# A change to a kernel

A Trainium2 kernel in raw Bass. Each change is traced through the code before it is run; then its result is given, and at the end why.

## The inputs

From the reference program:

~~~python
kernel_name = 'mk_conv_seq_d1_conv_nchw256_3f3193'
_drawn_inputs = setup_inputs
def setup_inputs(seed: int = 0):
    np.random.seed(seed)
    _w = jnp.asarray
    def _rec_inputs():
        import jax
        import jax.numpy as jnp
        _gk = jax.random.key(seed)
        x = -0.0002023 + 1 * jax.random.normal(jax.random.fold_in(_gk, 1), (32, 256, 28, 28), jnp.float32)
        return x
    x = _rec_inputs()
    def _L0_conv_setup():
        import jax, jax.numpy as jnp
        import numpy as np
        KH = KW = 9
        PAD = KH // 2
        NUM_LEVELS = 2
        ANG_LEVELS = 6
        FACBASE = 2
        NBINS = NUM_LEVELS * ANG_LEVELS
        BH, BW = (4, 3)
        EPS = 1e-05
        DN = ('NCHW', 'OIHW', 'NCHW')
        def _logpolar_masks():
            masks = np.zeros((NBINS, 1, KH, KW), np.float32)
            cy, cx = (KH // 2, KW // 2)
            two_pi = 2.0 * np.pi
            for i in range(KH):
                for j in range(KW):
                    dy, dx = (i - cy, j - cx)
                    r = np.hypot(dy, dx)
                    if r < 1.0:
                        continue
                    lev = int(np.floor(np.log(r) / np.log(FACBASE)))
                    lev = min(max(lev, 0), NUM_LEVELS - 1)
                    th = np.arctan2(dy, dx) % two_pi
                    ang = min(int(th / (two_pi / ANG_LEVELS)), ANG_LEVELS - 1)
                    masks[lev * ANG_LEVELS + ang, 0, i, j] = 1.0
            cnt = masks.sum(axis=(1, 2, 3), keepdims=True)
            return masks / np.maximum(cnt, 1.0)
        _MASKS = _logpolar_masks()
        def log_pooling(x):
            B, C, H, W = x.shape
            k = jnp.asarray(_MASKS, dtype=x.dtype)
            y = jax.lax.conv_general_dilated(x.reshape(B * C, 1, H, W), k, (1, 1), [(PAD, PAD), (PAD, PAD)], dimension_numbers=DN)
            y = y.reshape(B, C, BH, BW, H, W)
            y = y.transpose(0, 1, 4, 2, 5, 3)
            return y.reshape(B, C, BH * H, BW * W)
        key = jax.random.key(seed)
        ks = jax.random.split(key, 4)
        B, C, H, W = (32, 256, 28, 28)
        return {'x': jax.random.normal(ks[0], (B, C, H, W), jnp.float32), 'w_conv1': jax.random.normal(ks[1], (C, C, BH, BW), jnp.float32) * 0.02, 'w_center': jax.random.normal(ks[2], (C, C, 1, 1), jnp.float32) * 0.05, 'b_center': jax.random.normal(ks[3], (C,), jnp.float32) * 0.01, 'gamma': jnp.ones((C,), jnp.float32), 'beta': jnp.zeros((C,), jnp.float32)}
    _L0_conv_all = _L0_conv_setup()
    _L0_conv_in = {k: v for k, v in _L0_conv_all.items() if k in ('w_conv1', 'w_center', 'b_center', 'gamma', 'beta', )}
    del _L0_conv_all
    return {
        "x": x,
        "L0_conv_w_conv1": _L0_conv_in["w_conv1"],
        "L0_conv_w_center": _L0_conv_in["w_center"],
        "L0_conv_b_center": _L0_conv_in["b_center"],
        "L0_conv_gamma": _L0_conv_in["gamma"],
        "L0_conv_beta": _L0_conv_in["beta"],
    }
def setup_inputs(seed=0):
    import zlib
    import numpy as np
    out = dict(_drawn_inputs(seed))
    spreads = {'L0_conv_gamma': (1.0, 0.2), 'L0_conv_beta': (0.0, 0.1)}
    factors = {}
    for name, (base, spread) in spreads.items():
        noise = np.random.default_rng([zlib.crc32(name.encode()), seed]).standard_normal(out[name].shape)
        drawn = base * np.exp(spread * noise) if base else spread * noise
        out[name] = jnp.asarray(drawn.astype(out[name].dtype))
    for name, factor in factors.items():
        out[name] = (out[name] * factor).astype(out[name].dtype)
    return out
~~~

## The kernel

This version passes the check below.

~~~python
from contextlib import ExitStack
import concourse.bass as bass
import numpy as np
from concourse import mybir
def conv_bn_relu_program(nc, x, x_wide, w_raw, w_side, b_center, gamma, beta, out, y_dram):
    F32 = mybir.dt.float32
    F32R = mybir.dt.float32r
    ALU = mybir.AluOpType
    ACT = mybir.ActivationFunctionType
    AXIS_X = mybir.AxisListType.X
    IMAGES, P, CH, W, H = x.shape
    EDGE, RIM = 2, 4
    TALL_PITCH = H + 2 * RIM
    CHANNELS = P * CH
    HW = H * W
    U = W // 2
    HALF = U * H
    EPS = 1e-5
    SHORTER = HALF - U
    TALL = H + 2
    RAW_A, RAW_C, RAW_D, RAW_F, RAW_MID, RAW_OUTER = 0, 1, 2, 3, 4, 7
    RAW = 13
    TAP_M1, TAP_M2, TAP_C, TAP_D, TAP_F, TAP_A, TAP_OUTER = 0, 3, 6, 7, 8, 9, 10
    TAPS = 16
    INNER_TAPS = TAP_OUTER
    GROUPS = [(TAP_M1, TAP_C, None, 0.25), (TAP_C, TAP_D, RAW_C, 1.0), (TAP_D, TAP_F, RAW_D, 0.5),
              (TAP_F, TAP_A, RAW_F, -1.0), (TAP_A, TAP_OUTER, RAW_A, -0.5),
              (TAP_OUTER, TAP_OUTER + 2, RAW_OUTER, 1.0 / 14),
              (TAP_OUTER + 2, TAPS, RAW_OUTER + 2, 1.0 / 11)]
    M_GROUP, INNER_GROUPS, FIRST_OUTER_GROUP = 1, 5, 6
    PAIRS = 3
    PAIR_PLACES = [[(1, 0), (0, 0)], [(1, 0), (0, 0)], [(0, 2), (0, 0)]]
    PAIR_SHAPE = [(U - 1, H), (U - 1, H), (U, H - 2)]
    HALF_PLANE = (U - 1) * H
    assert HALF_PLANE == U * (H - 2)
    PAIR = 4 * HALF_PLANE
    ROW3_H, ROW3V_H = H + 4, H + 5
    EDGES = 4
    ROW3_AT, ROW3V_AT = 3, 2
    ROW2_H = ENDS_H = TALL_PITCH
    X_PAD = (W + 2) * H
    BANK = 512
    MBANK = 2 * CH
    ctx = ExitStack()
    with ctx:
        def sb(name, size, dt=F32):
            return ctx.enter_context(nc.sbuf_tensor(name, [P, size], dt))
        def sem(name):
            return ctx.enter_context(nc.semaphore(name))
        def view(buf, first, *dims):
            whole = buf[:, :]
            return bass.AP(whole.tensor, whole.offset + first, [list(whole.ap[0]), *map(list, dims)])
        start_of, end_of, used = {}, {}, [0]
        with ExitStack() as phase1:
            def reused(name, size, dt=F32):
                size = -(-size // 8) * 8
                start_of[name] = used[0]
                used[0] += size
                end_of[name] = used[0]
                return phase1.enter_context(nc.sbuf_tensor(name, [P, size], dt))
            w_stage = reused("w_stage", CH * RAW * CHANNELS)
            spare = reused("spare", 10 * CH * HW - CH * RAW * CHANNELS)
            w_first = reused("w_first", 2 * INNER_TAPS * CHANNELS, F32R)
            w_first_outer = reused("w_first_outer", 2 * (TAPS - INNER_TAPS) * CHANNELS, F32R)
            d03 = reused("d03", ROW3_H * (W + 3) + EDGES)
            row2 = reused("row2", (W + 3) * ROW2_H)
            ends = reused("ends", W * ENDS_H)
            INNER = 6 * HALF
            inner_split = reused("inner_split", 2 * INNER, F32R)
            w_inner = reused("w_inner", 2 * INNER_TAPS * CHANNELS, F32R)
            pooled_split = reused("pooled_split", PAIRS * 2 * PAIR, F32R)
            w_outer = reused("w_outer", 2 * (TAPS - INNER_TAPS) * CHANNELS, F32R)
        PLACE = CH * HW
        PART = 16 * PLACE
        assert PART <= start_of["inner_split"]
        phase2 = sb("phase2", PART)
        phase2_rest = sb("phase2_rest", used[0] - PART)
        def reused_view(first, *dims):
            if first < PART:
                return view(phase2, first, *dims)
            return view(phase2_rest, first - PART, *dims)
        x_pad = sb("x_pad", CH * X_PAD + 2 * H)
        y_stage = sb("y_stage", CH * HW)
        unread = sb("unread", HW)
        D1, D2, VD, SD = 0, HALF, 2 * HALF, 4 * HALF
        INNER_LOW = start_of["inner_split"] + INNER
        POOLED_LOW = start_of["pooled_split"] + PAIR
        def row3(first, *dims):
            return view(d03, ROW3_AT + first, *dims)
        def row3v(first, *dims):
            return reused_view(start_of["pooled_split"] + ROW3V_AT + first, *dims)
        def d_edges():
            return view(d03, 0, (TALL, 2 * U), (TALL - 1, 2))
        def row3v_edges():
            return row3v(-ROW3V_AT, (ROW3V_H, W + 3), (1, EDGES))
        def w_part(c, lo, tap):
            if tap < INNER_TAPS:
                return (w_first, w_inner)[c], (lo * INNER_TAPS + tap) * CHANNELS
            return (w_first_outer, w_outer)[c], (lo * (TAPS - INNER_TAPS) + tap - INNER_TAPS) * CHANNELS
        def w_sums(c, first, n):
            return view((y_stage, spare)[c], first * CHANNELS, (1, n * CHANNELS))
        LAST = IMAGES - 1
        PLACES = used[0] // PLACE
        SLOTS = 1 + PLACES // 2
        assert IMAGES % SLOTS == 0
        ROUNDS = IMAGES // SLOTS
        def places_within(name):
            return end_of[name] // PLACE
        AFTER_STAGE = places_within("spare")
        AFTER_FIRST_INNER = places_within("w_first")
        AFTER_FIRST = places_within("w_first_outer")
        AFTER_SUMS = places_within("ends")
        AFTER_INNER = places_within("w_inner")
        AFTER_PAIR = (start_of["pooled_split"] + 2 * 2 * PAIR) // PLACE
        ALL_PLACES = 2 * (SLOTS - 1)
        def tail_image(round_, d):
            turn = SLOTS * round_ + d
            return {0: LAST, 1: LAST - 1, LAST: 0}.get(turn, turn - 1)
        def y_place(image, first, *dims):
            if isinstance(image, int) and image == LAST - 1:
                return view(phase2, first, *dims)
            return view(y_stage, first, *dims)
        def y_slot(d):
            return y_stage[:, :] if d == 0 else reused_view(2 * (d - 1) * PLACE, (1, PLACE))
        def x_slot(d, o):
            if d == 0:
                return view(x_pad, o * X_PAD + 2 * H, (1, HW))
            return reused_view((2 * d - 1) * PLACE + o * HW, (1, HW))
        def x_slot_whole(d):
            if d == 0:
                return view(x_pad, 2 * H, (X_PAD, CH), (1, HW))
            return reused_view((2 * d - 1) * PLACE, (HW, CH), (1, HW))
        minus_pivot = sb("minus_pivot", CH)
        sums = sb("sums", 2 * CH * IMAGES)
        totals = sb("totals", 2 * CH)
        square = sb("square", CH)
        mean = sb("mean", CH)
        bias = sb("bias", CH)
        gam = sb("gam", CH)
        bet = sb("bet", CH)
        var = sb("var", CH)
        std = sb("std", CH)
        rstd = sb("rstd", CH)
        newton = sb("newton", CH)
        bn_scale = sb("bn_scale", CH)
        bn_shift = sb("bn_shift", CH)
        acc = ctx.enter_context(nc.psum_tensor("acc", [P, 8 * BANK], F32))
        params_loaded = sem("params_loaded")
        w_loaded = [[sem(f"w_loaded{c}{part}") for part in range(2)] for c in range(CH)]
        w_plus_ready = sem("w_plus_ready")
        w_sums_ready = sem("w_sums_ready")
        w_moved = sem("w_moved")
        w_hi_ready = sem("w_hi_ready")
        w_lo_ready = sem("w_lo_ready")
        zeroed = sem("zeroed")
        warmed_up = sem("warmed_up")
        x_loaded = [sem(f"x_loaded{c}") for c in range(CH)]
        d_ready = sem("d_ready")
        v_ready = sem("v_ready")
        inner_hi_ready = sem("inner_hi_ready")
        inner_lo_ready = sem("inner_lo_ready")
        row2_begun = sem("row2_begun")
        row2_ready = sem("row2_ready")
        ends_begun = sem("ends_begun")
        sum_turns = sem("sum_turns")
        row3_ready = sem("row3_ready")
        row3v_ready = sem("row3v_ready")
        box4_ready = sem("box4_ready")
        box3_ready = sem("box3_ready")
        ends_ready = sem("ends_ready")
        pooled_ready = sem("pooled_ready")
        pooled_hi_ready = sem("pooled_hi_ready")
        pooled_lo_ready = sem("pooled_lo_ready")
        m_done = sem("m_done")
        inner_done = sem("inner_done")
        pooled_done = sem("pooled_done")
        m_copied = sem("m_copied")
        middle_summed = sem("middle_summed")
        middle_taken = sem("middle_taken")
        y_ready = sem("y_ready")
        y_saved = sem("y_saved")
        pivot_ready = sem("pivot_ready")
        y_measured = sem("y_measured")
        bn_chain = sem("bn_chain")
        var_ready = sem("var_ready")
        std_ready = sem("std_ready")
        bn_ready = sem("bn_ready")
        tail_loaded = [sem(f"tail_loaded{d}") for d in range(SLOTS)]
        tail_x_loaded = [sem(f"tail_x_loaded{d}") for d in range(SLOTS)]
        scaled = sem("scaled")
        relu_done = sem("relu_done")
        stored = [sem(f"stored{d}") for d in range(SLOTS)]
        WARM_UP = 70
        KINDS = 2
        MOMENTS = KINDS * CH
        FREE = 1
        def wait_from_one(engine, semaphore, count):
            if isinstance(count, int) and count <= 0:
                return
            engine.wait_ge(semaphore, count)
        block = ctx.enter_context(nc.Block())
        ZEROED = 9
        @block.gpsimd
        def _(pool):
            n = 0
            for edge in (std[:, :], pooled_split[:, 2 * PAIR:2 * PAIR + HALF], row2[:, :], ends[:, :],
                         x_pad[:, 0:2 * H], x_pad[:, X_PAD:X_PAD + 2 * H], x_pad[:, CH * X_PAD:], d_edges(), row3v_edges()):
                if edge.dtype == F32R:
                    edge = edge.bitcast(F32)
                nc.gpsimd.memset(edge, 0.0).then_inc(zeroed, 1)
                n += 1
            assert n == ZEROED
            def add_from(image, c, buf, first_column, n_columns):
                return pool.dma_start(view(buf, 0, (1, n_columns * TALL_PITCH)),
                                      x_wide[bass.ds(image, 1), :, c, bass.ds(
                                          (first_column + EDGE) * TALL_PITCH, n_columns * TALL_PITCH)]
                                      .rearrange("n p f -> p (n f)"), accum_op=ALU.add)
            def wait_first(semaphore, count):
                pool.wait_ge(semaphore, count)
                nc.gpsimd.sem_inc(sum_turns, 1)
            def image_sums(image):
                for c in range(CH):
                    s = CH * image + c
                    wait_first(row2_begun, s + 1)
                    add_from(image, c, row2, -1, W + 3).then_inc(row2_ready, 16)
                    wait_first(ends_begun, s + 1)
                    add_from(image, c, ends, 2, W).then_inc(ends_ready, 16)
                    if isinstance(image, int) and c == 0:
                        sum_weights()
            def sum_weights():
                parts = [w_side[:, k, :] for k in range(3)]
                parts += 2 * [w_raw[:, 1, RAW_MID:RAW_MID + 3, :].rearrange("p k o -> p (k o)")]
                pool.dma_start(w_sums(1, 0, 3), parts[0]).then_inc(w_plus_ready, 16)
                for k in range(1, len(parts)):
                    wait_first(w_plus_ready, 16 * k)
                    pool.dma_start(w_sums(1, 0, 3), parts[k], accum_op=ALU.add).then_inc(w_plus_ready, 16)
            image_sums(0)
            with pool.Fori(1, IMAGES) as image:
                image_sums(image)
            for round_ in range(1, ROUNDS):
                for d in range(SLOTS):
                    pool.wait_ge(stored[d], 16 * round_)
                    pool.dma_start(x_slot_whole(d), x[tail_image(round_, d)].rearrange("p c w h -> p c (w h)"))\
                        .then_inc(tail_x_loaded[d], 16)
        @block.sync
        def _(sp):
            def load_x(image, c):
                sp.dma_start(view(x_pad, c * X_PAD + 2 * H, (1, HW)),
                             x[bass.ds(image, 1), :, c].rearrange("n p w h -> p (n w h)"))\
                    .then_inc(x_loaded[c], 16)
            def load_weights(c, part):
                first, end = ((0, RAW_OUTER), (RAW_OUTER, RAW))[part]
                sp.dma_start(view(w_stage, (c * RAW + first) * CHANNELS, (1, (end - first) * CHANNELS)),
                             w_raw[:, c, first:end, :].rearrange("p k o -> p (k o)"))\
                    .then_inc(w_loaded[c][part], 16)
            def image_steps(image, first=False, last=False):
                for c in range(CH):
                    if not last:
                        sp.wait_ge(row3_ready, CH * image + c + 1)
                        sp.wait_ge(v_ready, CH * image + c + 1)
                        sp.wait_ge(ends_begun, CH * image + c + 1)
                        load_x(image + 1, c)
                    if c == 0 and not first and not last:
                        sp.wait_ge(y_ready, CH * image + FREE)
                        sp.dma_start(y_dram[bass.ds(image - 1, 1)].rearrange("n p f -> p (n f)"),
                                     y_stage[:, :]).then_inc(y_saved, 16)
            def load_tail_y(round_, d):
                sp.dma_start(y_slot(d), y_dram[tail_image(round_, d)]).then_inc(tail_loaded[d], 16)
            def load_tail_x(round_, d):
                sp.dma_start(x_slot_whole(d), x[tail_image(round_, d)].rearrange("p c w h -> p c (w h)"))\
                    .then_inc(tail_loaded[d], 16)
            def load_places(first, end):
                for k in range(max(first, 1), min(end, ALL_PLACES)):
                    (load_tail_x if k % 2 else load_tail_y)(0, 1 + k // 2)
            load_x(0, 0)
            load_weights(0, 0)
            sp.wait_ge(row2_ready, 16)
            load_weights(0, 1)
            load_x(0, 1)
            load_weights(1, 0)
            load_weights(1, 1)
            for dst, src in ((bias, b_center), (gam, gamma), (bet, beta)):
                sp.dma_start(dst[:, :], src).then_inc(params_loaded, 16)
            image_steps(0, first=True)
            with sp.Fori(1, LAST - 2) as image:
                image_steps(image)
            image_steps(LAST - 2)
            sp.wait_ge(w_lo_ready, CH * len(GROUPS))
            sp.wait_ge(y_saved, 16 * (LAST - 3))
            load_places(1, 2)
            image_steps(LAST - 1)
            load_places(2, 9)
            image_steps(LAST, last=True)
            sp.wait_ge(y_saved, 16 * (LAST - 1))
            load_places(9, AFTER_STAGE)
            sp.wait_ge(inner_done, CH * IMAGES - 1)
            load_places(AFTER_STAGE, AFTER_FIRST_INNER)
            sp.wait_ge(pooled_done, PAIRS * (CH * IMAGES - 1))
            load_places(AFTER_FIRST_INNER, AFTER_FIRST)
            sp.wait_ge(inner_lo_ready, 2 * CH * IMAGES)
            sp.wait_ge(pooled_ready, PAIRS * CH * IMAGES)
            load_places(AFTER_FIRST, AFTER_SUMS)
            sp.wait_ge(inner_done, CH * IMAGES)
            load_places(AFTER_SUMS, AFTER_INNER)
            sp.wait_ge(pooled_done, PAIRS * CH * IMAGES - 1)
            load_places(AFTER_INNER, AFTER_PAIR)
            sp.wait_ge(pooled_done, PAIRS * CH * IMAGES)
            load_places(AFTER_PAIR, ALL_PLACES)
            for round_ in range(1, ROUNDS):
                for d in range(SLOTS):
                    sp.wait_ge(stored[d], 16 * round_)
                    load_tail_y(round_, d)
            for d in range(SLOTS):
                sp.wait_ge(stored[d], 16 * ROUNDS)
        @block.scalar
        def _(act):
            def split_weights(c, groups):
                for g in groups:
                    a, b, raw, factor = GROUPS[g]
                    if raw is None:
                        act.wait_ge(w_sums_ready, c + 1)
                        source = w_sums(c, 0, b - a)
                    else:
                        act.wait_ge(w_loaded[c][raw >= RAW_OUTER], 16)
                        source = view(w_stage, (c * RAW + raw) * CHANNELS, (1, (b - a) * CHANNELS))
                    dst, at = w_part(c, 0, a)
                    nc.scalar.activation(view(dst, at, (1, (b - a) * CHANNELS)), source, ACT.Copy,
                                         scale=factor).then_inc(w_hi_ready, 1)
            def split_inner(s):
                act.wait_ge(v_ready, s + 1)
                nc.scalar.activation(view(inner_split, 0, (1, SD)), reused_view(INNER_LOW, (1, SD)), ACT.Copy)\
                    .then_inc(inner_hi_ready, 1)
                nc.scalar.activation(view(inner_split, SD, (HALF, 2), (H, U), (1, H)),
                                     view(d03, 2, (U * TALL - 2, 2), (TALL, U), (1, H)), ACT.Copy)\
                    .then_inc(inner_hi_ready, 1)
            def begin_sum(image, c, buf, n_columns, begun):
                act.wait_ge(x_loaded[c], 16 * (image + 1))
                nc.scalar.activation(view(buf, RIM, (TALL_PITCH, n_columns), (1, H)),
                                     view(x_pad, c * X_PAD, (H, n_columns), (1, H)), ACT.Copy).then_inc(begun, 1)
            def begin_row2(image, c):
                begin_sum(image, c, row2, W + 3, row2_begun)
            def begin_ends(image, c):
                begin_sum(image, c, ends, W, ends_begun)
            def split_pooled(s, j):
                act.wait_ge(pooled_ready, PAIRS * s + j + 1)
                nc.scalar.activation(view(pooled_split, 2 * j * PAIR, (1, PAIR)),
                                     reused_view(POOLED_LOW + 2 * j * PAIR, (1, PAIR)), ACT.Copy)\
                    .then_inc(pooled_hi_ready, 1)
            def copy_middle(image):
                act.wait_ge(m_done, image + 1)
                wait_from_one(act, y_measured, MOMENTS * image)
                if isinstance(image, int) and image == LAST:
                    act.wait_ge(y_saved, 16 * (LAST - 1))
                else:
                    wait_from_one(act, y_saved, 16 * image)
                if isinstance(image, int) and image == 0:
                    act.wait_ge(w_lo_ready, CH * len(GROUPS))
                for m in range(2):
                    nc.scalar.activation(y_place(image, m * H, (HW, CH), (2 * H, U), (1, H)),
                                         view(acc, (MBANK + CH * m) * BANK, (BANK, CH), (1, U), (U, H)), ACT.Copy)\
                        .then_inc(m_copied, 1)
            def make_pivot():
                for o in range(CH):
                    act.wait_ge(y_ready, o + 1 + FREE)
                    wait_from_one(act, pivot_ready, o)
                    nc.scalar.activation(unread[:, :], view(y_stage, o * HW, (1, HW)), ACT.Identity,
                                         scale=-1.0 / HW, accum_out=minus_pivot[:, o:o + 1])\
                        .then_inc(pivot_ready, 1)
            def measure(image, o):
                act.wait_ge(y_ready, CH * image + o + 1 + FREE)
                act.wait_ge(pivot_ready, CH)
                for kind, function in enumerate((ACT.Identity, ACT.Square)):
                    wait_from_one(act, y_measured, MOMENTS * image + KINDS * o + kind)
                    nc.scalar.activation(unread[:, :], y_place(image, o * HW, (1, HW)), function,
                                         bias=minus_pivot[:, o:o + 1],
                                         accum_out=sums[:, bass.ds((kind * CH + o) * IMAGES + image, 1)])\
                        .then_inc(y_measured, 1)
            def image_steps(image, first=False, second=False, last=False):
                for c in range(CH):
                    s = CH * image + c
                    if c == 0 and not first:
                        copy_middle(image - 1)
                    split_inner(s)
                    if c == 1 and not first:
                        measure(image - 1, 1)
                    if first:
                        split_weights(c, range(len(GROUPS)))
                        act.wait_ge(warmed_up, 1)
                    following = (image, 1) if c == 0 else (image + 1, 0)
                    ended = last and c == CH - 1
                    split_pooled(s, 0)
                    act.wait_ge(pooled_ready, PAIRS * s + 2)
                    if not ended:
                        begin_row2(*following)
                    split_pooled(s, 1)
                    split_pooled(s, 2)
                    if not ended:
                        begin_ends(*following)
                    if second and c == 0:
                        make_pivot()
                    if c == 0 and not first:
                        measure(image - 1, 0)
            act.sem_inc(m_copied, FREE)
            act.wait_ge(zeroed, 1)
            nc.scalar.activation(std[:, :], std[:, :], ACT.Sqrt)
            act.wait_ge(zeroed, ZEROED)
            begin_row2(0, 0)
            begin_ends(0, 0)
            image_steps(0, first=True)
            image_steps(1, second=True)
            with act.Fori(2, LAST) as image:
                image_steps(image)
            image_steps(LAST, last=True)
            copy_middle(LAST)
            for o in range(CH):
                measure(LAST, o)
            act.wait_ge(var_ready, 1)
            nc.scalar.activation(std[:, :], var[:, :], ACT.Sqrt).then_inc(std_ready, 1)
            act.wait_ge(bn_ready, 1)
            for round_ in range(ROUNDS):
                for d in range(SLOTS):
                    turn = round_ * SLOTS + d
                    for o in range(CH):
                        act.wait_ge(scaled, CH * turn + o + 1)
                        nc.scalar.activation(x_slot(d, o), x_slot(d, o), ACT.Relu,
                                             bias=bn_shift[:, o:o + 1]).then_inc(relu_done, 1)
                    act.wait_ge(relu_done, CH * (turn + 1))
                    act.dma_start(out[tail_image(round_, d)].rearrange("p c w h -> p c (w h)"),
                                  x_slot_whole(d)).then_inc(stored[d], 16)
        @block.vector
        def _(dve):
            add = lambda out_, a, b: nc.vector.tensor_tensor(out_, a, b, ALU.add)
            sub = lambda out_, a, b: nc.vector.tensor_tensor(out_, a, b, ALU.subtract)
            chain = [0]
            def link(ins):
                chain[0] += 1
                ins.then_inc(bn_chain, 1)
                dve.wait_ge(bn_chain, chain[0])
            def transform_weights(c):
                def raw(k, n=1):
                    return view(w_stage, (c * RAW + k) * CHANNELS, (1, n * CHANNELS))
                def side(k, n=1):
                    return view(y_stage, (3 + k) * CHANNELS, (1, n * CHANNELS))
                dve.wait_ge(w_loaded[c][0], 16)
                if c == 1:
                    dve.wait_ge(w_plus_ready, 5 * 16)
                    nc.vector.scalar_tensor_tensor(out=w_sums(1, 3, 3), in0=raw(RAW_MID, 3), scalar=-4.0,
                                                   in1=w_sums(1, 0, 3), op0=ALU.mult, op1=ALU.add)\
                        .then_inc(w_sums_ready, 1)
                    return
                nc.vector.scalar_tensor_tensor(out=side(0), in0=raw(RAW_F), scalar=2.0, in1=raw(RAW_D),
                                               op0=ALU.mult, op1=ALU.add)
                add(side(1), raw(RAW_A), raw(RAW_D))
                nc.vector.scalar_tensor_tensor(out=side(2), in0=raw(RAW_C), scalar=2.0, in1=raw(RAW_A),
                                               op0=ALU.mult, op1=ALU.add).then_inc(w_moved, 1)
                dve.wait_ge(w_moved, 1)
                nc.vector.scalar_tensor_tensor(out=view(y_stage, 0, (1, 3 * CHANNELS)), in0=raw(RAW_MID, 3),
                                               scalar=2.0, in1=side(0, 3), op0=ALU.mult, op1=ALU.add)\
                    .then_inc(w_moved, 1)
                dve.wait_ge(w_moved, 2)
                nc.vector.scalar_tensor_tensor(out=side(0, 3), in0=raw(RAW_MID, 3), scalar=-2.0,
                                               in1=side(0, 3), op0=ALU.mult, op1=ALU.add)\
                    .then_inc(w_sums_ready, 1)
            def lo_of_weights(c, groups):
                for g in groups:
                    a, b, raw, factor = GROUPS[g]
                    dve.wait_ge(w_hi_ready, c * len(GROUPS) + g + 1)
                    if raw is None:
                        source = w_sums(c, 0, b - a)
                    else:
                        source = view(w_stage, (c * RAW + raw) * CHANNELS, (1, (b - a) * CHANNELS))
                    hi, hi_at = w_part(c, 0, a)
                    lo, lo_at = w_part(c, 1, a)
                    nc.vector.scalar_tensor_tensor(
                        out=view(lo, lo_at, (1, (b - a) * CHANNELS)), in0=source, scalar=factor,
                        in1=view(hi, hi_at, (1, (b - a) * CHANNELS)).bitcast(F32),
                        op0=ALU.mult, op1=ALU.subtract).then_inc(w_lo_ready, 1)
            every_other_column = (2 * H, U), (1, H)
            def take_middle(image):
                dve.wait_ge(m_copied, 2 * image + 2 + FREE)
                even, odd = (y_place(image, q * H, (HW, CH), *every_other_column) for q in range(2))
                add(even, even, odd).then_inc(middle_summed, 1)
                dve.wait_ge(middle_summed, image + 1)
                nc.vector.scalar_tensor_tensor(out=odd, in0=odd, scalar=-2.0, in1=even,
                                               op0=ALU.mult, op1=ALU.add).then_inc(middle_taken, 1)
            def take_y(image):
                dve.wait_ge(pooled_done, PAIRS * CH * (image + 1))
                dve.wait_ge(middle_taken, image + 1 + FREE)
                for o in range(CH):
                    y = y_place(image, o * HW, (H, 2), (2 * H, U), (1, H))
                    add(y, view(acc, 2 * o * BANK, (BANK, 2), (H, U), (1, H)), y).then_inc(y_ready, 1)
            def pooled_place(s, j, first, *dims):
                wait_from_one(dve, pooled_done, PAIRS * s - PAIRS + j + 1)
                return reused_view(POOLED_LOW + 2 * j * PAIR + first, *dims)
            def pooled_sums(s, j, box, box_at, box_between, box_h, other, other_at, other_between, other_h):
                u, h = PAIR_SHAPE[j]
                add(pooled_place(s, j, 0, (PAIR // 2, 2), (h, 2 * u), (1, h)),
                    box(box_at, (box_between, 2), (box_h, 2 * u), (1, h)),
                    view(other, other_at, (other_between, 2), (other_h, 2 * u), (1, h))).then_inc(pooled_ready, 1)
            def short_sum(s, m):
                u, h = PAIR_SHAPE[2]
                return add(pooled_place(s, 2, m * PAIR // 2, (HALF_PLANE, 2), (h, u), (1, h)),
                           row3(ROW3_H + 1 + 4 * m, (ROW3_H, 2), (2 * ROW3_H, u), (1, h)),
                           view(ends, RIM - 2 + 6 * m, (ENDS_H, 2), (2 * ENDS_H, u), (1, h)))
            def lo_of_pooled(s, j):
                dve.wait_ge(pooled_hi_ready, PAIRS * s + j + 1)
                sub(view(pooled_split, (2 * j + 1) * PAIR, (1, PAIR)),
                    reused_view(POOLED_LOW + 2 * j * PAIR, (1, PAIR)),
                    view(pooled_split, 2 * j * PAIR, (1, PAIR)).bitcast(F32))\
                    .then_inc(pooled_lo_ready, 1)
            def columns(c, first_column, step, n, *more):
                return view(x_pad, c * X_PAD + (first_column + 2) * H, *more, (step * H, n), (1, H))
            def differences(image, c):
                s = CH * image + c
                dve.wait_ge(x_loaded[c], 16 * (image + 1))
                wait_from_one(dve, pooled_ready, PAIRS * s)
                if not (isinstance(image, int) and s == 0):
                    nc.vector.memset(d_edges(), 0.0)
                sub(view(d03, 1, (U * TALL, 2), (TALL, U), (1, H)),
                    columns(c, -1, 2, U, (H, 2)), columns(c, 1, 2, U, (H, 2))).then_inc(d_ready, 1)
                even, odd = (view(x_pad, c * X_PAD + (q + 2) * H, *every_other_column) for q in range(2))
                wait_from_one(dve, inner_done, s)
                add(reused_view(INNER_LOW + D1, (1, U), (U, H)), even, odd)
                sub(reused_view(INNER_LOW + D2, (1, U), (U, H)), odd, even)
                dve.wait_ge(d_ready, s + 1)
                add(reused_view(INNER_LOW + VD, (HALF, 2), (H, U), (1, H)),
                    view(d03, 0, (U * TALL + 1, 2), (TALL, U), (1, H)),
                    view(d03, 1, (U * TALL + 1, 2), (TALL, U), (1, H))).then_inc(v_ready, 1)
            def lo_of_sums(s):
                dve.wait_ge(inner_hi_ready, 2 * s + 1)
                sub(view(inner_split, INNER, (1, SD)), reused_view(INNER_LOW, (1, SD)),
                    view(inner_split, 0, (1, SD)).bitcast(F32)).then_inc(inner_lo_ready, 1)
            def lo_of_shifted(s):
                dve.wait_ge(inner_hi_ready, 2 * s + 2)
                sub(view(inner_split, INNER + SD, (HALF, 2), (H, U), (1, H)),
                    view(d03, 2, (U * TALL - 2, 2), (TALL, U), (1, H)),
                    view(inner_split, SD, (HALF, 2), (H, U), (1, H)).bitcast(F32)).then_inc(inner_lo_ready, 1)
            def three_columns(image, c):
                s = CH * image + c
                dve.wait_ge(x_loaded[c], 16 * (image + 1))
                dve.wait_ge(row2_ready, 16 * (s + 1))
                wait_from_one(dve, pooled_done, PAIRS * s - PAIRS + 1)
                if not (isinstance(image, int) and s == 0):
                    nc.vector.memset(row3v_edges(), 0.0)
                dve.wait_ge(inner_lo_ready, 2 * s + 2)
                nc.vector.memset(row3(-ROW3_AT, (ROW3_H, W + 3), (1, EDGES)), 0.0)
                add(row3(1, (ROW3_H, W + 2), (1, H)), view(row2, 4, (ROW2_H, W + 2), (1, H)),
                    columns(c, 0, 1, W + 2)).then_inc(row3_ready, 1)
                dve.wait_ge(row3_ready, s + 1)
                add(row3v(2, (ROW3V_H, W + 2), (1, H + 1)), row3(0, (ROW3_H, W + 2), (1, H + 1)),
                    row3(1, (ROW3_H, W + 2), (1, H + 1))).then_inc(row3v_ready, 1)
            def boxes(s):
                dve.wait_ge(row3v_ready, s + 1)
                three = row3(1, (ROW3_H, W + 2), (1, H + 2))
                add(three, row3v(1, (ROW3V_H, W + 2), (1, H + 2)), three).then_inc(box3_ready, 1)
                dve.wait_ge(box3_ready, s + 1)
                four = row3v(0, (ROW3V_H, W + 2), (1, H + 3))
                add(four, four, row3v(2, (ROW3V_H, W + 2), (1, H + 3))).then_inc(box4_ready, 1)
            def first_sum(s):
                dve.wait_ge(box4_ready, s + 1)
                pooled_sums(s, 0, row3v, 0, 4 * ROW3V_H + 3, ROW3V_H, row2, 0, 5 * ROW2_H + 8, ROW2_H)
            def second_sum(s):
                dve.wait_ge(box3_ready, s + 1)
                pooled_sums(s, 1, row3, 4, 4 * ROW3_H - 4, ROW3_H, row2, 8, 5 * ROW2_H - 8, ROW2_H)
            def third_sum(s):
                dve.wait_ge(ends_ready, 16 * (s + 1))
                short_sum(s, 0)
                short_sum(s, 1).then_inc(pooled_ready, 1)
            def first_image():
                for c in range(CH):
                    differences(0, c)
                    transform_weights(c)
                    lo_of_sums(c)
                    lo_of_weights(c, range(INNER_GROUPS))
                    lo_of_shifted(c)
                    three_columns(0, c)
                    boxes(c)
                    first_sum(c)
                    second_sum(c)
                    lo_of_weights(c, [FIRST_OUTER_GROUP - 1])
                    lo_of_pooled(c, 0)
                    third_sum(c)
                    lo_of_weights(c, range(FIRST_OUTER_GROUP, len(GROUPS)))
                    lo_of_pooled(c, 1)
                    lo_of_pooled(c, 2)
            def image_steps(image, second=False):
                for c in range(CH):
                    s = CH * image + c
                    differences(image, c)
                    if c == 0:
                        take_middle(image - 1)
                    else:
                        lo_of_pooled(s - 1, PAIRS - 1)
                    lo_of_sums(s)
                    lo_of_shifted(s)
                    three_columns(image, c)
                    if second and c == 0:
                        take_y(image - 1)
                    boxes(s)
                    if not second and c == 0:
                        take_y(image - 1)
                    first_sum(s)
                    second_sum(s)
                    lo_of_pooled(s, 0)
                    third_sum(s)
                    lo_of_pooled(s, 1)
                    if c == CH - 1:
                        lo_of_pooled(s, PAIRS - 1)
            dve.sem_inc(y_ready, FREE)
            dve.sem_inc(middle_taken, FREE)
            dve.wait_ge(zeroed, ZEROED)
            first_image()
            image_steps(1, second=True)
            with dve.Fori(2, LAST) as image:
                image_steps(image)
            image_steps(LAST)
            take_middle(LAST)
            take_y(LAST)
            dve.wait_ge(y_measured, MOMENTS * IMAGES)
            link(nc.vector.reduce_sum(totals[:, :], view(sums, 0, (IMAGES, 2 * CH), (1, IMAGES)), AXIS_X))
            link(nc.vector.tensor_scalar(totals[:, :], totals[:, :], 1.0 / (IMAGES * HW), None, ALU.mult))
            link(nc.vector.tensor_tensor(square[:, :], totals[:, 0:CH], totals[:, 0:CH], ALU.mult))
            link(sub(var[:, :], totals[:, CH:2 * CH], square[:, :]))
            nc.vector.tensor_scalar(var[:, :], var[:, :], 0.0, EPS, ALU.max, ALU.add).then_inc(var_ready, 1)
            dve.wait_ge(params_loaded, 48)
            dve.wait_ge(pivot_ready, CH)
            link(sub(mean[:, :], totals[:, 0:CH], minus_pivot[:, :]))
            link(add(mean[:, :], mean[:, :], bias[:, :]))
            link(sub(bn_shift[:, :], bias[:, :], mean[:, :]))
            dve.wait_ge(std_ready, 1)
            link(nc.vector.reciprocal(rstd[:, :], std[:, :]))
            link(nc.vector.tensor_tensor(newton[:, :], rstd[:, :], rstd[:, :], ALU.mult))
            link(nc.vector.tensor_tensor(newton[:, :], newton[:, :], var[:, :], ALU.mult))
            link(nc.vector.tensor_scalar(newton[:, :], newton[:, :], -0.5, 1.5, ALU.mult, ALU.add))
            link(nc.vector.tensor_tensor(rstd[:, :], rstd[:, :], newton[:, :], ALU.mult))
            link(nc.vector.tensor_tensor(bn_scale[:, :], rstd[:, :], gam[:, :], ALU.mult))
            link(nc.vector.tensor_tensor(bn_shift[:, :], bn_shift[:, :], bn_scale[:, :], ALU.mult))
            add(bn_shift[:, :], bn_shift[:, :], bet[:, :]).then_inc(bn_ready, 1)
            for round_ in range(ROUNDS):
                for d in range(SLOTS):
                    wait_from_one(dve, tail_loaded[d], 16 * round_ + 32 * (d > 0) - 16 * (d == 1))
                    wait_from_one(dve, tail_x_loaded[d], 16 * round_)
                    for o in range(CH):
                        nc.vector.scalar_tensor_tensor(
                            out=x_slot(d, o), in0=y_slot(d)[:, o * HW:(o + 1) * HW],
                            scalar=bn_scale[:, o:o + 1], in1=x_slot(d, o), op0=ALU.mult, op1=ALU.add)\
                            .then_inc(scaled, 1)
        @block.tensor
        def _(pe):
            def products(c, o, tap, place, buf, hi, lo, *dims, start=False, stop=False):
                hi_w, hi_at = w_part(c, 0, tap)
                lo_w, lo_at = w_part(c, 1, tap)
                hi_w, lo_w = (view(w, at + o * P, (1, P)) for w, at in ((hi_w, hi_at), (lo_w, lo_at)))
                hi_in, lo_in = view(buf, hi, *dims), view(buf, lo, *dims)
                nc.tensor.matmul(place, hi_w, hi_in, start=start, stop=False)
                nc.tensor.matmul(place, lo_w, hi_in, start=False, stop=False)
                return nc.tensor.matmul(place, hi_w, lo_in, start=False, stop=stop)
            pe.wait_ge(zeroed, 2)
            zeros = pooled_split[:, 2 * PAIR:2 * PAIR + HALF]
            for k in range(WARM_UP):
                warm = nc.tensor.matmul(view(acc, 7 * BANK, (1, HALF)), zeros[:, 0:P], zeros,
                                        start=True, stop=True)
            warm.then_inc(warmed_up, 1)
            with pe.Fori(0, IMAGES) as image:
                for c in range(CH):
                    s = CH * image + c
                    pe.wait_ge(w_lo_ready, c * len(GROUPS) + M_GROUP)
                    pe.wait_ge(inner_lo_ready, 2 * s + 1)
                    if c == 0:
                        pe.wait_ge(m_copied, 2 * image + FREE)
                    for m, (tap, data) in enumerate(((TAP_M1, D1), (TAP_M2, D2))):
                        for o in range(CH):
                            bank = (MBANK + CH * m + o) * BANK
                            products(c, o, tap + 1, view(acc, bank, (1, HALF)),
                                     inner_split, data, INNER + data, (1, HALF), start=c == 0)
                            products(c, o, tap, view(acc, bank + U, (1, SHORTER)),
                                     inner_split, data, INNER + data, (1, SHORTER))
                            last = products(c, o, tap + 2, view(acc, bank, (1, SHORTER)),
                                            inner_split, data + U, INNER + data + U, (1, SHORTER), stop=c == CH - 1)
                    if c == CH - 1:
                        last.then_inc(m_done, 1)
                    pe.wait_ge(w_lo_ready, c * len(GROUPS) + INNER_GROUPS)
                    pe.wait_ge(inner_lo_ready, 2 * s + 2)
                    for o in range(CH):
                        if c == 0:
                            pe.wait_ge(y_ready, CH * image + FREE)
                        for q, (with_v, with_d) in enumerate(((TAP_D, TAP_C), (TAP_A, TAP_F))):
                            place = view(acc, (2 * o + q) * BANK, (1, HALF))
                            at = VD + q * HALF
                            products(c, o, with_v, place, inner_split, at, INNER + at, (1, HALF), start=c == 0)
                            at = SD + q * HALF
                            last = products(c, o, with_d, place, inner_split, at, INNER + at, (1, HALF))
                    last.then_inc(inner_done, 1)
                    for j in range(PAIRS):
                        pe.wait_ge(w_lo_ready, c * len(GROUPS) + min(FIRST_OUTER_GROUP + j, len(GROUPS)))
                        pe.wait_ge(pooled_lo_ready, PAIRS * s + j + 1)
                        u, h = PAIR_SHAPE[j]
                        for m, (u0, h0) in enumerate(PAIR_PLACES[j]):
                            for o in range(CH):
                                for q in range(2):
                                    place = view(acc, (2 * o + q) * BANK + u0 * H + h0, (H, u), (1, h))
                                    between, step = (HALF_PLANE, h) if j == 2 else (h, 2 * h)
                                    at = 2 * j * PAIR + m * PAIR // 2 + q * between
                                    last = products(c, o, TAP_OUTER + 2 * j + m, place, pooled_split, at, at + PAIR,
                                                    (step, u), (1, h), stop=c == CH - 1 and j == PAIRS - 1 and m == 1)
                        last.then_inc(pooled_done, 1)
def kernel(x, L0_conv_w_conv1, L0_conv_w_center, L0_conv_b_center, L0_conv_gamma, L0_conv_beta):
    import numpy as np
    import concourse.bacc as bacc
    from concourse import mybir
    from concourse.bass_utils import run_bass_kernel_spmd
    images, channels, height, width = x.shape
    halves = channels // 128
    w = np.asarray(L0_conv_w_conv1).reshape(channels, channels, -1).transpose(1, 2, 0)
    center = np.asarray(L0_conv_w_center).reshape(channels, channels).T[:, None, :]
    w = np.concatenate([w, center], axis=1)
    order = [0, 2, 3, 5, 4, w.shape[1] - 1, 1, 9, 6, 8, 11, 10, 7]
    by_half = np.arange(channels).reshape(128, halves).T.reshape(-1)
    w_raw = np.ascontiguousarray(w[:, order][:, :, by_half].reshape(128, halves, len(order), channels))
    a, c, d, f = (w_raw[:, 1, k] for k in range(4))
    w_side = np.stack([np.concatenate(part, axis=1) for part in ((d, d, a), (f, a, c), (f, np.zeros_like(a), c))], axis=1)
    def per_partition(v):
        return np.ascontiguousarray(np.asarray(v).reshape(128, -1))
    x_cols = np.ascontiguousarray(
        np.asarray(x).reshape(images, 128, halves, height, width).transpose(0, 1, 2, 4, 3))
    x_wide = np.pad(x_cols, ((0, 0), (0, 0), (0, 0), (2, 2), (4, 4))).reshape(images, 128, halves, -1)
    arrays = {
        "x": x_cols,
        "x_wide": x_wide,
        "w_raw": w_raw,
        "w_side": np.ascontiguousarray(w_side),
        "b_center": per_partition(L0_conv_b_center),
        "gamma": per_partition(L0_conv_gamma),
        "beta": per_partition(L0_conv_beta),
    }
    nc = bacc.Bacc("TRN2", target_bir_lowering=False, num_devices=1)
    f32 = mybir.dt.float32
    args = [nc.dram_tensor(name, a.shape, f32, kind="ExternalInput").ap() for name, a in arrays.items()]
    out = nc.dram_tensor("out", (images, 128, halves, width, height), f32, kind="ExternalOutput").ap()
    y_dram = nc.dram_tensor("y_dram", (images, 128, halves * height * width), f32, kind="Internal").ap()
    conv_bn_relu_program(nc, *args, out, y_dram)
    result = run_bass_kernel_spmd(nc, [arrays], core_ids=[0])
    got = np.asarray(result.results[0]["out"]).reshape(images, 128, halves, width, height)
    return np.ascontiguousarray(got.transpose(0, 1, 2, 4, 3)).reshape(images, channels, height, width)
~~~

## The check

Each version is built for the chip and then run in the instruction-level simulator with its race detector on. The run must end, and the outputs must be finite and agree with the reference within bounds. A version can fail by a data race, a semaphore race, a deadlock, NaN or inf, wrong values, a read of memory that it has not written, or a refusal by the build. The simulator fills memory that was never written with NaN and refuses most reads of bytes that still belong to an earlier tile.

## Change 1, to the kernel above

~~~diff
--- before.py
+++ after.py
@@ -99,6 +99,13 @@
             return (w_first_outer, w_outer)[c], (lo * (TAPS - INNER_TAPS) + tap - INNER_TAPS) * CHANNELS
         def w_sums(c, first, n):
             return view((y_stage, spare)[c], first * CHANNELS, (1, n * CHANNELS))
+        ALL_LO = len(GROUPS) + INNER_GROUPS
+        def outer_weights(g):
+            a, b = (t - INNER_TAPS for t in GROUPS[g][:2])
+            n = (1, (b - a) * CHANNELS)
+            return (view(w_outer, a * CHANNELS, n),
+                    reused_view(start_of["w_outer"] + (TAPS - INNER_TAPS + a) * CHANNELS, n),
+                    view(spare, (6 + a) * CHANNELS, n))
         LAST = IMAGES - 1
         PLACES = used[0] // PLACE
         SLOTS = 1 + PLACES // 2
@@ -152,6 +159,9 @@
         w_moved = sem("w_moved")
         w_hi_ready = sem("w_hi_ready")
         w_lo_ready = sem("w_lo_ready")
+        w_outer_hi_ready = sem("w_outer_hi_ready")
+        w_outer_begun = sem("w_outer_begun")
+        w_outer_lo_ready = [sem(f"w_outer_lo_ready{k}") for k in range(2)]
         zeroed = sem("zeroed")
         warmed_up = sem("warmed_up")
         x_loaded = [sem(f"x_loaded{c}") for c in range(CH)]
@@ -225,8 +235,8 @@
                     add_from(image, c, row2, -1, W + 3).then_inc(row2_ready, 16)
                     wait_first(ends_begun, s + 1)
                     add_from(image, c, ends, 2, W).then_inc(ends_ready, 16)
-                    if isinstance(image, int) and c == 0:
-                        sum_weights()
+                    if isinstance(image, int):
+                        (sum_weights, low_outer_weights)[c]()
             def sum_weights():
                 parts = [w_side[:, k, :] for k in range(3)]
                 parts += 2 * [w_raw[:, 1, RAW_MID:RAW_MID + 3, :].rearrange("p k o -> p (k o)")]
@@ -234,6 +244,11 @@
                 for k in range(1, len(parts)):
                     wait_first(w_plus_ready, 16 * k)
                     pool.dma_start(w_sums(1, 0, 3), parts[k], accum_op=ALU.add).then_inc(w_plus_ready, 16)
+            def low_outer_weights():
+                for g in range(INNER_GROUPS, len(GROUPS)):
+                    high, low, whole = outer_weights(g)
+                    wait_first(w_outer_begun, g - INNER_GROUPS + 1)
+                    pool.dma_start(low, whole, accum_op=ALU.add).then_inc(w_outer_lo_ready[g - INNER_GROUPS], 16)
             image_sums(0)
             with pool.Fori(1, IMAGES) as image:
                 image_sums(image)
@@ -285,7 +300,9 @@
             with sp.Fori(1, LAST - 2) as image:
                 image_steps(image)
             image_steps(LAST - 2)
-            sp.wait_ge(w_lo_ready, CH * len(GROUPS))
+            sp.wait_ge(w_lo_ready, ALL_LO)
+            for k in range(2):
+                sp.wait_ge(w_outer_lo_ready[k], 16)
             sp.wait_ge(y_saved, 16 * (LAST - 3))
             load_places(1, 2)
             image_steps(LAST - 1)
@@ -326,6 +343,15 @@
                     dst, at = w_part(c, 0, a)
                     nc.scalar.activation(view(dst, at, (1, (b - a) * CHANNELS)), source, ACT.Copy,
                                          scale=factor).then_inc(w_hi_ready, 1)
+            def begin_outer_weights(g):
+                a, b, raw, factor = GROUPS[g]
+                high, low, whole = outer_weights(g)
+                source = view(w_stage, (RAW + raw) * CHANNELS, (1, (b - a) * CHANNELS))
+                act.wait_ge(w_loaded[1][1], 16)
+                nc.scalar.activation(high, source, ACT.Copy, scale=factor).then_inc(w_outer_hi_ready, 1)
+                nc.scalar.activation(whole, source, ACT.Copy, scale=factor)
+                act.wait_ge(w_outer_hi_ready, g - INNER_GROUPS + 1)
+                nc.scalar.activation(low, high.bitcast(F32), ACT.Copy, scale=-1.0).then_inc(w_outer_begun, 1)
             def split_inner(s):
                 act.wait_ge(v_ready, s + 1)
                 nc.scalar.activation(view(inner_split, 0, (1, SD)), reused_view(INNER_LOW, (1, SD)), ACT.Copy)\
@@ -354,7 +380,7 @@
                 else:
                     wait_from_one(act, y_saved, 16 * image)
                 if isinstance(image, int) and image == 0:
-                    act.wait_ge(w_lo_ready, CH * len(GROUPS))
+                    act.wait_ge(w_lo_ready, ALL_LO)
                 for m in range(2):
                     nc.scalar.activation(y_place(image, m * H, (HW, CH), (2 * H, U), (1, H)),
                                          view(acc, (MBANK + CH * m) * BANK, (BANK, CH), (1, U), (U, H)), ACT.Copy)\
@@ -380,12 +406,16 @@
                     s = CH * image + c
                     if c == 0 and not first:
                         copy_middle(image - 1)
+                    if first and c == 1:
+                        begin_outer_weights(INNER_GROUPS)
                     split_inner(s)
                     if c == 1 and not first:
                         measure(image - 1, 1)
                     if first:
-                        split_weights(c, range(len(GROUPS)))
+                        split_weights(c, range(len(GROUPS) if c == 0 else INNER_GROUPS))
                         act.wait_ge(warmed_up, 1)
+                    if first and c == 1:
+                        begin_outer_weights(INNER_GROUPS + 1)
                     following = (image, 1) if c == 0 else (image + 1, 0)
                     ended = last and c == CH - 1
                     split_pooled(s, 0)
@@ -577,10 +607,12 @@
                     boxes(c)
                     first_sum(c)
                     second_sum(c)
-                    lo_of_weights(c, [FIRST_OUTER_GROUP - 1])
+                    if c == 0:
+                        lo_of_weights(c, [FIRST_OUTER_GROUP - 1])
                     lo_of_pooled(c, 0)
                     third_sum(c)
-                    lo_of_weights(c, range(FIRST_OUTER_GROUP, len(GROUPS)))
+                    if c == 0:
+                        lo_of_weights(c, range(FIRST_OUTER_GROUP, len(GROUPS)))
                     lo_of_pooled(c, 1)
                     lo_of_pooled(c, 2)
             def image_steps(image, second=False):
@@ -692,7 +724,10 @@
                             last = products(c, o, with_d, place, inner_split, at, INNER + at, (1, HALF))
                     last.then_inc(inner_done, 1)
                     for j in range(PAIRS):
-                        pe.wait_ge(w_lo_ready, c * len(GROUPS) + min(FIRST_OUTER_GROUP + j, len(GROUPS)))
+                        if c == 0:
+                            pe.wait_ge(w_lo_ready, min(FIRST_OUTER_GROUP + j, len(GROUPS)))
+                        elif j < 2:
+                            pe.wait_ge(w_outer_lo_ready[j], 16)
                         pe.wait_ge(pooled_lo_ready, PAIRS * s + j + 1)
                         u, h = PAIR_SHAPE[j]
                         for m, (u0, h0) in enumerate(PAIR_PLACES[j]):
~~~

### Trace

1. The hunks in order.
- `ALL_LO` = 7 + 5 = 12. `outer_weights(g)` gives `high` in `w_outer`, `low` through `reused_view` at `start_of["w_outer"]`, and `whole` in `spare`.
- New semaphores `w_outer_hi_ready`, `w_outer_begun`, `w_outer_lo_ready[0..1]`.
- Pool calls `low_outer_weights` at image 0, c = 1: two accumulating DMAs, `whole` into `low`.
- SP waits `w_lo_ready >= 12` and both `w_outer_lo_ready` before `load_places(1, 2)`.
- ACT gains `begin_outer_weights`: three activations per group.
- `copy_middle(0)` waits on `ALL_LO`.
- ACT calls `begin_outer_weights(5)` before `split_inner(1)` and `(6)` after `split_weights(1, range(5))`.
- DVE drops `lo_of_weights` of groups 5 and 6 for c = 1.
- PE waits `w_outer_lo_ready[j]` for c = 1, j < 2.

2. Shapes. TAP_OUTER = 10, TAPS = 16, CHANNELS = 256. Group 5 has a, b = 0, 2 and group 6 has 2, 6. `high` covers 0..512 and 512..1536 of `w_outer`, as `w_part(1, 0, tap)` does. `low` starts at (6 + a)·256, equal to `w_part(1, 1, tap)` = (6 + tap − 10)·256. `spare` holds 10·2·784 − 2·13·256 = 9024 floats. `whole` covers 1536..2048 and 2048..3072, in bounds and clear of `w_sums(1, ·)` at 0..1536. The source `(RAW + raw)` is the c = 1 source of `split_weights`. Low = whole − high, the value DVE formed before.

3. Which name does `low` carry? PART = 16·1568 = 25088 ≤ `start_of["inner_split"]`, so `low` is a view of `phase2_rest`, while PE reads the same bytes as `w_outer`. `phase1` closes before `phase2` and `phase2_rest` are allocated, and `reused_view` subtracts PART. The addresses therefore coincide if the allocator reuses the freed range from the same base.

4. Under which name was each byte PE reads last written in the passing code? `differences` writes `reused_view(INNER_LOW + D1)`. ACT reads it under that same `phase2_rest` name in `split_inner`. Then `lo_of_sums` does `sub(view(inner_split, INNER, ...), reused_view(INNER_LOW, ...), ...)`, which rewrites the bytes under the name `inner_split` before PE reads them. `lo_of_pooled` does the same for `pooled_split`. `row3v` is written and read through `reused_view`, and `split_pooled(s, 0)` afterwards rewrites `pooled_split` 0..PAIR by name. In every such case the last writer before a read uses the reader's name.

5. The new path breaks that pattern. The low half of `w_outer`, floats 1536..3072, was written by `lo_of_weights(1, …)` through `view(lo, lo_at, …)` with `lo = w_outer`. Those calls are now under `if c == 0`. The remaining writers are ACT's `activation(low, high.bitcast(F32), …, scale=-1.0)` and `pool.dma_start(low, whole, accum_op=ALU.add)`, both under `phase2_rest`. No line writes `w_outer` 1536..3072 under its own name.

6. The first read. Image 0, c = 1, j = 0, m = 0, o = 0: `products(1, 0, 10, …)` takes `lo_w = view(w_outer, 1536, (1, P))` and issues `matmul(place, lo_w, hi_in, …)`. The bytes were last written as `phase2_rest`, and never as `w_outer`. The simulator refuses most reads of bytes that still belong to another tile. This read happens on every schedule. One uncertainty remains: the printed lines do not show how ownership is tracked for raw tensors that alias, and the Trainium skill does not say. A second concern sits at the same matmul: a float32r operand whose producer wrote float32, where before the DVE output was float32r. The Trainium skill, "DMA: Bandwidth & Descriptors", states only that a DMA into float32r casts and needs GpSimd. Here the DMA is float32 to float32, so that rule is not touched, and a build refusal cannot be derived from it.

7. Semaphore counts. `w_hi_ready`: c = 0 gives 7, c = 1 gives 5. DVE waits `c*7 + g + 1`, at most 12 for c = 1, g = 4, which is met. `w_lo_ready` reaches 7 + 5 = 12 = `ALL_LO`. PE waits 7 + 1 = 8 and 7 + 5 = 12 for c = 1, and 1, 5, 6, 7, 7 for c = 0. All are reachable. `w_outer_hi_ready` waits 1 then 2 and `w_outer_begun` waits 1 then 2, each fed by one engine. Each accumulating DMA has its own semaphore, waited at the full 16. Pairs use taps 10–11 (group 5), 12–13 and 14–15 (group 6). j = 2 is covered by the wait at j = 1.

8. Deadlock? ACT in `begin_outer_weights(5)` waits only `w_loaded[1][1]`, which SP issues after `row2_ready >= 16`, early. Pool reaches `low_outer_weights` after `ends_begun >= 2`, given by ACT in c = 0. It waits `w_outer_begun >= 2`, given after `split_weights(1, …)`, which needs `w_sums_ready >= 2` from `transform_weights(1)`. That needs `w_plus_ready` 80 from `sum_weights`, issued earlier on Pool. `row2` and `ends` DMAs for s = 1 are issued before the block. `row2_begun >= 3` comes after `begin_outer_weights(6)` on ACT. The chain has no cycle.

9. Is `whole` complete when the DMA reads it? Its activation has no increment. The increment sits on the third activation, two instructions later on ACT, and Pool waits on it. The Trainium skill, "PSUM — Partial Sum Buffer", calls the ScalarE queue strict FIFO and says engine-attached increments fire on completion. The kernel's `differences` relies likewise on `v_ready` for earlier unsignalled DVE writes, but that alone does not close it. Completion order on ACT is not stated outright, so a small race risk stays. The read of `high` is closed by `act.wait_ge(w_outer_hi_ready, …)`. The accumulate's read of `low` is closed by `wait_first(w_outer_begun, …)`.

10. Reuse of the staging bytes. `w_stage` is 0..6656 and `spare` 6656..15680, so `whole` is at 8192..9728, places 5 and 6. SP's first tail load follows both `w_outer_lo_ready` waits, so the DMA reads and ACT's `w_stage` reads are done. `y_place(LAST-1)` writes `phase2` 0..1568, the c = 0 stage, read only by groups counted in `w_lo_ready`. `copy_middle(0)` overwrites `y_stage` after 12, which covers `w_sums(0)`. Nothing else used `w_outer`'s low bytes earlier, so the new writes meet no prior reader.

11. Weighing. Counts, waits, shapes and values hold, and no cycle exists. The ordering of step 9 is a possible but unlikely race. The read in step 6 is met on every schedule: `matmul` reads `w_outer` 1536.. after only `phase2_rest` wrote it, where the passing code always rewrote such bytes under the reader's name. A build check on the float32r operand would come earlier but is not supported by any printed rule. The forecast is a refused read of bytes belonging to another tile, with a pass as the alternative if ownership follows addresses only.

Verdict before the run: it reads memory that it has not written, or goes out of bounds (chance of passing: 30 in 100).

### Result

The version read memory that it had not written, or went out of bounds.

~~~text
RuntimeError: Attempt to read data for sbuf tensor w_outer (id: 16) accessed memory that's potentially conflicting with
  - phase2_rest (line 47, 
~~~

## Trying a fix

Steps 5 and 6 found this fault: w_outer (id: 16) is the matmul's low operand, and phase2_rest (line 47, where the message is cut) is the alias that wrote it. A float32r ACT copy into w_outer supplies the reader's name and type.

~~~diff
--- before.py
+++ after.py
@@ -105,5 +105,5 @@
             n = (1, (b - a) * CHANNELS)
             return (view(w_outer, a * CHANNELS, n),
-                    reused_view(start_of["w_outer"] + (TAPS - INNER_TAPS + a) * CHANNELS, n),
+                    view(spare, (6 + TAPS - INNER_TAPS + a) * CHANNELS, n),
                     view(spare, (6 + a) * CHANNELS, n))
         LAST = IMAGES - 1
@@ -302,6 +302,5 @@
             image_steps(LAST - 2)
             sp.wait_ge(w_lo_ready, ALL_LO)
-            for k in range(2):
-                sp.wait_ge(w_outer_lo_ready[k], 16)
+            sp.wait_ge(w_outer_hi_ready, 4)
             sp.wait_ge(y_saved, 16 * (LAST - 3))
             load_places(1, 2)
@@ -353,4 +352,11 @@
                 act.wait_ge(w_outer_hi_ready, g - INNER_GROUPS + 1)
                 nc.scalar.activation(low, high.bitcast(F32), ACT.Copy, scale=-1.0).then_inc(w_outer_begun, 1)
+            def finish_outer_weights(g):
+                a, b, raw, factor = GROUPS[g]
+                high, low, whole = outer_weights(g)
+                dst, at = w_part(1, 1, a)
+                act.wait_ge(w_outer_lo_ready[g - INNER_GROUPS], 16)
+                nc.scalar.activation(view(dst, at, (1, (b - a) * CHANNELS)), low, ACT.Copy)\
+                    .then_inc(w_outer_hi_ready, 1)
             def split_inner(s):
                 act.wait_ge(v_ready, s + 1)
@@ -427,4 +433,7 @@
                     if not ended:
                         begin_ends(*following)
+                    if first and c == 1:
+                        for g in range(INNER_GROUPS, len(GROUPS)):
+                            finish_outer_weights(g)
                     if second and c == 0:
                         make_pivot()
@@ -728,5 +737,5 @@
                             pe.wait_ge(w_lo_ready, min(FIRST_OUTER_GROUP + j, len(GROUPS)))
                         elif j < 2:
-                            pe.wait_ge(w_outer_lo_ready[j], 16)
+                            pe.wait_ge(w_outer_hi_ready, 3 + j)
                         pe.wait_ge(pooled_lo_ready, PAIRS * s + j + 1)
                         u, h = PAIR_SHAPE[j]
~~~

The sums now form in spare floats 3072..4608 of 9024, and ACT writes them into w_outer as float32r. Its semaphore reaches 3 and 4 after the two high parts, matching PE's waits; SP waits for 4 before reusing spare. ACT waits for Pool DMAs that need nothing later from ACT, so no cycle appears. The remaining risk is the unsignalled whole activation or another hidden fault, both less likely than a pass. Chance of passing: 83 in 100.

The patched version passed the check.

The pass confirms the staging in `spare`, the ACT copy and the new waits together; the patched version was not run on a chip. "w_outer (id: 16) is the matmul's low operand" is read from the code: the printed message names no instruction. The patch removes what the check refuses, the read under another tensor's name. PE's read was already ordered after the write before the patch, so the patch is not shown to mend any fault that a chip would meet. ACT now waits for both Pool sums and runs two more activations.

## Why change 1 failed

The refusal follows the tensor's name and not the address: most reads under this name of bytes last written under another tensor's name are refused. The rule comes from the check and the message. Before the change, the c = 1 calls of `lo_of_weights` for groups 5 and 6 wrote the low half through `w_part`, so DVE wrote under the name that PE reads.

The fault reported is the checker's. In the failing version `w_outer_lo_ready` already orders PE's read after the accumulating DMA.

The trace in hindsight. Steps 5 and 6 decided it. Two clauses elsewhere are false as written. Step 8 says `begin_outer_weights(5)` waits only on `w_loaded[1][1]`; it also waits on `w_outer_hi_ready`, which ACT's own first activation raises, so no cycle follows. Step 10 says `phase2` 0..1568 is read only by groups counted in `w_lo_ready`; `transform_weights(0)` reads those bytes too, ahead of the groups that the count covers.

Step 3 rested on an assumption, that the allocator reuses the freed range from the same base; the message confirms that the two tensors overlap. Step 6 left ownership open: the message shows that it follows names for aliasing raw tensors. Its float32r concern is settled for the build, which accepted the failing version and let it run as far as the read.

The unsignalled write of `whole` in step 9 stands unchanged in the patched version, so the race detector accepts it; that pass settles nothing about the chip.

To carry over. When a change moves the writer of a buffer that aliases another SBUF tensor, check that the last write before each read uses the reader's tensor name. Where a DMA has to form the value in another dtype, one way that passed this check is to form it in a staging tensor and copy it under the reader's name, with every reader and every reuse of the staging bytes waiting for that copy.
